# AdaLN Mamba-2 block: chunked scan, gated output, sign-weight feed-forward, fp32

A Trainium2 kernel in Tile, and a series of changes to it. Each change is traced through the code, then its result is given.

The kernel walks 64 units, one per half `h` (8), chunk `c` (2) and group pair `gp` (4), in a step loop that also runs the functions filed in `steps`. Front functions normalise, project and convolve each half, writing `B`, `C`, `xs`, `z`, `st` and the padded `xpads`. Each of steps 0 to 63 runs the filed functions, then `burst` and `stage2` for the current unit, then any `ahead` units of `POST`, then `stage0` and `stage1` for the unit two places on, if there is one. Four `decays` buffers rotate by pairs, and `ahead` can also use the freed `win` columns. `tail1`, `tail2` and `tail3` apply the output projection, second norm and feed-forward per chunk and store to `out`; tracked tile accesses supply the semaphores that order the engines.

## The inputs

The reference program's inputs, by name, type and shape:

~~~text
L0_attn_input_: float32 [4, 512, 512]
L0_attn_in_proj_w: float32 [3136, 512]
L0_attn_conv1d_weight: float32 [2048, 1, 4]
L0_attn_conv1d_bias: float32 [2048]
L0_attn_z_bias: float32 [1024]
L0_attn_D: float32 [64]
L0_attn_out_proj_w: float32 [512, 1024]
L0_ffn_weight: float32 [512, 512]
L0_ffn_bias: float32 [512]
L0_c: float32 [4, 512]
L0_wmod: float32 [512, 3072]
~~~

## The kernel

This version passes the check below.

~~~python
from contextlib import ExitStack
from functools import partial
import numpy as np
import concourse.bass as bass
import concourse.tile as tile
from concourse import mybir
from concourse._compat import with_exitstack
from concourse.masks import make_identity
F32 = mybir.dt.float32
AF = mybir.ActivationFunctionType
ALU = mybir.AluOpType
AX = mybir.AxisListType
PSUM = bass.MemoryType.PSUM
P = 128
B, L, DM = 4, 512, 512
DI, NS, NG, NH = 1024, 64, 8, 64
HD = DI // NH
HPG = NH // NG
KS = 4
NCONV = DI + 2 * NG * NS
PROJ = NCONV + DI + NH
CH = 128
T = 256
NHALF = B * L // T
HPB = L // T
NK = DM // P
NKI = DI // P
EPS = 1e-5
SERIES = [1.0 / k for k in range(17, 1, -2)]
@with_exitstack
def adaln_mamba_block(
    ctx: ExitStack,
    tc: tile.TileContext,
    x: bass.AP,
    w_inT: bass.AP,
    conv_w: bass.AP,
    conv_b: bass.AP,
    z_b: bass.AP,
    d_skip: bass.AP,
    w_outT: bass.AP,
    ffn_w: bass.AP,
    ffn_b: bass.AP,
    cT: bass.AP,
    w_mod: bass.AP,
    out: bass.AP,
):
    nc = tc.nc
    mm = nc.tensor.matmul
    def bc(ap, n):
        return ap.unsqueeze(2).to_broadcast([ap.shape[0], ap.shape[1], n])
    def bc_mid(ap, n):
        return ap.unsqueeze(1).to_broadcast([ap.shape[0], n, ap.shape[1]])
    keep = ctx.enter_context(tc.tile_pool(name="keep", bufs=1))
    dram = ctx.enter_context(tc.tile_pool(name="dram", bufs=1, space=bass.MemoryType.DRAM))
    ps = ctx.enter_context(tc.tile_pool(name="ps", bufs=5, space=PSUM))
    wk = ctx.enter_context(tc.tile_pool(name="wk", bufs=2))
    xs_of = {}
    def load_x(h, queue=nc.sync):
        tiles = []
        for j in range(2):
            xt = wk.tile([P, DM], F32, tag="xa", name=f"x_{h}_{j}", bufs=3)
            queue.dma_start(xt, x[h * T + j * CH : h * T + (j + 1) * CH, :])
            tiles.append(xt)
        xs_of[h] = tiles
    ct = keep.tile([P, NK, B], F32, name="ct")
    nc.sync.dma_start(ct, cT)
    load_x(0, nc.scalar)
    ident = keep.tile([P, P], F32, name="ident")
    make_identity(nc, ident)
    ones = keep.tile([P, P], F32, name="ones")
    nc.gpsimd.memset(ones, 1.0)
    upto = keep.tile([P, P], F32, name="upto")
    nc.gpsimd.affine_select(
        out=upto, in_=ones, compare_op=ALU.is_ge, fill=0.0, base=0,
        pattern=[[1, P]], channel_multiplier=-1,
    )
    mhalf = keep.tile([P, 2], F32, name="mhalf")
    nc.gpsimd.memset(mhalf, -0.5)
    NXP = 4
    xpads = []
    for i in range(NXP):
        xp = keep.tile([P, 2, 2 * HPG * 2 * HD], F32, name=f"xpad{i}")
        nc.gpsimd.memset(xp, 0.0)
        xpads.append(xp)
    NE = 4
    decays = []
    for i in range(NE):
        et = keep.tile([P, HPG, CH], F32, name=f"decay{i}")
        nc.gpsimd.memset(et[CH // 2 :, :, 0 : CH // 2], 0.0)
        decays.append(et)
    win = keep.tile([P, NK, PROJ], F32, name="win")
    wout = keep.tile([P, NKI, DM], F32, name="wout")
    bwT = keep.tile([P, NK, DM], F32, name="bwT")
    modT = keep.tile([P, 4, NK, B], F32, name="modT")
    gate_d = dram.tile([B, 3, DM], F32, name="gate_d")
    sums_d = dram.tile([NHALF, 2, NH, CH], F32, name="sums_d")
    e_d = dram.tile([NHALF, 2, NH, CH], F32, name="e_d")
    r_d = dram.tile([NHALF, NH, 2, CH], F32, name="r_d")
    w_in_v = w_inT.rearrange("(k p) e -> p k e", p=P)
    def load_win(lo, hi, after=None):
        d = nc.sync.dma_start(win[:, :, lo:hi], w_in_v[:, :, lo:hi])
        if after is not None:
            tc.add_manual_dep(
                d.ins, after, mybir.DependencyInfo(mybir.DependencyClass.Sync, mybir.DependencyReason.DATA)
            )
    wm_v = w_mod.rearrange("(k p) e -> p k e", p=P)
    wms = {}
    def load_wm(t6, tiles):
        for k in range(NK):
            wms[t6, k] = tiles[k]
            last = nc.sync.dma_start(tiles[k], wm_v[:, k, t6 * DM : (t6 + 1) * DM])
        return last.ins.name
    def wm_tiles(t6, tag, bufs):
        return [wk.tile([P, DM], F32, tag=tag, name=f"wm{t6}_{k}", bufs=bufs) for k in range(NK)]
    wm1 = load_wm(1, wm_tiles(1, "z", 6))
    wm0 = load_wm(0, wm_tiles(0, "xs", 4))
    load_win(NCONV + DI, PROJ, wm1)
    load_win(DI, DI + NS * NG // 2, wm1)
    cw = keep.tile([P, NCONV // P, KS], F32, name="cw")
    nc.sync.dma_start(cw, conv_w)
    cb = keep.tile([P, NCONV // P], F32, name="cb")
    nc.sync.dma_start(cb, conv_b)
    zb = keep.tile([P, NKI], F32, name="zb")
    nc.sync.dma_start(zb, z_b)
    dsk = keep.tile([P, 1], F32, name="dsk")
    for c in range(2):
        nc.sync.dma_start(dsk[c * NH : (c + 1) * NH, :], d_skip.unsqueeze(1))
    load_win(DI + NS * NG, NCONV - NS * NG // 2, wm0)
    load_win(0, DI // 2)
    load_win(NCONV, NCONV + DI // 2)
    load_win(DI + NS * NG // 2, DI + NS * NG)
    load_win(NCONV - NS * NG // 2, NCONV)
    load_wm(2, [wout[:, k] for k in range(NK)])
    load_win(DI // 2, DI)
    load_wm(5, [wout[:, NK + k] for k in range(NK)])
    load_win(NCONV + DI // 2, NCONV + DI)
    sc = keep.tile([P, NK, 32], F32, name="sc")
    nc.vector.memset(sc, 0.0)
    ch = keep.tile([P, NK, B], F32, name="ch")
    th0 = keep.tile([P, NK, B], F32, name="th0")
    nc.vector.tensor_scalar(ch, ct, 0.5, None, ALU.mult)
    nc.scalar.activation(th0, ch, AF.Tanh)
    nc.vector.scalar_tensor_tensor(sc[:, :, 0:B], th0, 1.0, ch, ALU.add, ALU.mult)
    sel = keep.tile([P, B], F32, name="sel")
    nc.vector.tensor_add(sel, ident[:, 0:B], ident[:, 32 : 32 + B])
    for k in range(2, NK):
        nc.vector.tensor_add(sel, sel, ident[:, 32 * k : 32 * k + B])
    def scale_small():
        for v in (cw, cb, zb):
            nc.vector.tensor_scalar(v, v, 0.5, None, ALU.mult)
    def first_cols(t6, slot):
        pg = ps.tile([P, DM], F32, tag="mm", name=f"pg{t6}")
        for k in range(NK):
            mm(pg[32 * k : 32 * k + 32, :], sc[:, k, :], wms[t6, k], start=True, stop=True)
        row = wk.tile([P, DM], F32, tag="h2", name=f"row{t6}")
        nc.vector.tensor_copy(row, pg)
        pm = ps.tile([P, NK, B], F32, tag="mm", name=f"pm{t6}")
        for dt in range(NK):
            mm(pm[:, dt, :], row[:, dt * P : (dt + 1) * P], sel, start=True, stop=True)
        nc.vector.tensor_scalar(modT[:, slot], pm, 1.0 if t6 in (1, 4) else 0.0, None, ALU.add)
    def mod_row(t6):
        pg = ps.tile([B, DM], F32, tag="mm", name=f"pg{t6}")
        for k in range(NK):
            mm(pg, sc[:, k, 0:B], wms[t6, k], start=(k == 0), stop=(k == NK - 1))
        return pg
    def mod_cols(t6, slot):
        pg = mod_row(t6)
        row = wk.tile([B, DM], F32, tag="h2", name=f"row{t6}")
        nc.vector.tensor_scalar(row, pg, 1.0 if t6 in (1, 4) else 0.0, None, ALU.add)
        pm = ps.tile([P, NK, B], F32, tag="mm", name=f"pm{t6}")
        for dt in range(NK):
            nc.tensor.transpose(pm[:, dt, :], row[:, dt * P : (dt + 1) * P], ident[:B, :B])
        nc.vector.tensor_copy(modT[:, slot], pm)
    def gate_row(t6, res):
        pg = mod_row(t6)
        g = wk.tile([B, DM], F32, tag="t", name=f"g{t6}", bufs=1)
        sg = wk.tile([B, DM], F32, tag="h2", name=f"sg{t6}")
        ab = wk.tile([B, DM], F32, tag="h2", name=f"ab{t6}")
        nc.vector.tensor_copy(g, pg)
        nc.vector.tensor_scalar(sg, g, 0.0, 2.0, ALU.is_ge, ALU.mult)
        nc.vector.scalar_tensor_tensor(ab, g, -1.0, g, ALU.mult, ALU.max)
        nc.vector.tensor_scalar(ab, ab, 0.25, None, ALU.max)
        nc.vector.scalar_tensor_tensor(res, sg, -1.0, ab, ALU.add, ALU.mult)
    def gates_out():
        grow = wk.tile([B, 3, DM], F32, tag="gates", name="grow", bufs=1)
        brow = wk.tile([B, DM], F32, tag="th", name="brow")
        nc.sync.dma_start(brow, ffn_b.partition_broadcast(B))
        gate_row(2, grow[:, 0, :])
        gate_row(5, grow[:, 1, :])
        nc.vector.tensor_mul(grow[:, 2, :], grow[:, 1, :], brow)
        nc.sync.dma_start(gate_d, grow)
    def late_mod():
        load_wm(4, [bwT[:, k] for k in range(NK)])
        mod_cols(4, 3)
        load_wm(3, [bwT[:, k] for k in range(NK)])
        mod_cols(3, 2)
    def load_wout():
        nc.sync.dma_start(wout, w_outT.rearrange("(k p) e -> p k e", p=P))
    sws = {}
    def signs(o):
        fw = wk.tile([P, DM], F32, tag="h2", name=f"fw{o}")
        nc.sync.dma_start(fw, ffn_w[o * P : (o + 1) * P, :])
        alpha = wk.tile([P, 1], F32, tag="rs1", name=f"alpha{o}")
        nc.vector.tensor_reduce(alpha, fw, AX.X, ALU.add, apply_absolute_value=True)
        nc.vector.tensor_scalar(alpha, alpha, 1.0 / DM, None, ALU.mult)
        sw = wk.tile([P, DM], F32, tag="CB"[o % 2], name=f"sw{o}", bufs=3)
        nc.vector.tensor_scalar(sw, fw, 0.0, 2.0, ALU.is_ge, ALU.mult)
        nc.vector.tensor_scalar(sw, sw, -1.0, alpha, ALU.add, ALU.mult)
        nc.vector.tensor_sub(sw, sw, fw)
        nc.vector.tensor_add(sw, sw, fw)
        sws[o] = sw
    def turned_signs(h, o):
        sw = sws.pop(o)
        pt = ps.tile([P, NK, P], F32, tag="mm", name=f"pbw{o}")
        for i in range(NK):
            nc.tensor.transpose(pt[:, i, :], sw[:, i * P : (i + 1) * P], ident)
        nc.scalar.copy(bwT[:, :, o * P : (o + 1) * P], pt)
    def layer_norm(tiles, name, into=None):
        n = len(tiles)
        st = wk.tile([P, n, 6], F32, tag=f"st{n}", name=f"st_{name}")
        mv = wk.tile([P, n, 2], F32, tag=f"mv{n}", name=f"mv_{name}")
        rs = wk.tile([P, n], F32, tag=f"rs{n}", name=f"rs_{name}")
        for j, t in enumerate(tiles):
            nc.vector.bn_stats(st[:, j, :], t)
            nc.vector.bn_aggr(mv[:, j, :], st[:, j, :])
        nc.vector.tensor_scalar(rs, mv[:, :, 1], EPS, None, ALU.add)
        nc.gpsimd.tensor_tensor(rs, rs, mhalf[:, :n], ALU.pow)
        for j, t in enumerate(tiles):
            nc.vector.tensor_scalar(
                into[j], t, mv[:, j, 0:1], rs[:, j : j + 1], ALU.subtract, ALU.mult
            )
    H = [dict(B={}, C={}, xt={}, xs={}, bt={}, z={}) for _ in range(NHALF)]
    def f_norm(h):
        H[h]["xn"] = xs_of.pop(h)
        layer_norm(H[h]["xn"], f"a{h}", H[h]["xn"])
    def f_hT(h):
        b = h // HPB
        hT = wk.tile([P, NK, KS - 1 + T], F32, tag="hT", name=f"hT_{h}")
        if h % HPB == 0:
            nc.gpsimd.memset(hT[:, :, 0 : KS - 1], 0.0)
        else:
            nc.gpsimd.tensor_copy(hT[:, :, 0 : KS - 1], H[h - 1]["hT"][:, :, T:])
        for d2 in range(NK // 2):
            pt = ps.tile([P, 2, T], F32, tag="mm", name=f"phT_{h}_{d2}")
            for q in range(2):
                dt = 2 * d2 + q
                for j in range(2):
                    nc.tensor.transpose(
                        pt[:, q, j * CH : (j + 1) * CH], H[h]["xn"][j][:, dt * P : (dt + 1) * P], ident
                    )
            for q in range(2):
                dt = 2 * d2 + q
                nc.scalar.activation(
                    hT[:, dt, KS - 1 :], pt[:, q, :], AF.Identity,
                    bias=modT[:, 0, dt, b : b + 1], scale=modT[:, 1, dt, b : b + 1],
                )
        H[h]["hT"] = hT
    def f_dt(h):
        hT = H[h]["hT"]
        def small(tag, bufs=1):
            return wk.tile([P, CH], F32, tag=tag, name=f"{tag}_{h}", bufs=bufs)
        pa = ps.tile([P, CH], F32, tag="mm", name=f"pa_{h}")
        for k in range(NK):
            for c in range(2):
                mm(pa[c * NH : (c + 1) * NH, :], win[:, k, NCONV + DI :],
                   hT[:, k, KS - 1 + c * CH : KS - 1 + (c + 1) * CH], start=(k == 0), stop=(k == NK - 1))
        u, r, q, dt, relu = (small(n) for n in ("du", "dr", "dq", "da", "dl"))
        nc.vector.tensor_scalar(relu, pa, 0.0, None, ALU.max)
        nc.scalar.activation(u, pa, AF.Abs)
        nc.scalar.activation(u, u, AF.Exp, scale=-1.0)
        nc.vector.tensor_scalar(r, u, 2.0, None, ALU.add)
        nc.vector.reciprocal(r, r)
        nc.vector.tensor_mul(u, u, r)
        nc.vector.tensor_mul(q, u, u)
        nc.vector.tensor_scalar(dt, q, SERIES[0], None, ALU.mult)
        for cf in SERIES[1:]:
            nc.vector.scalar_tensor_tensor(dt, dt, cf, q, ALU.add, ALU.mult)
        nc.vector.scalar_tensor_tensor(dt, dt, 1.0, u, ALU.add, ALU.mult)
        nc.vector.scalar_tensor_tensor(dt, dt, 2.0, relu, ALU.mult, ALU.add)
        up = relu
        nc.vector.tensor_tensor_scan(up, ones, dt, 0.0, ALU.mult, ALU.add)
        sh = small("sh", 2)
        nc.vector.tensor_scalar(sh, up, up[:, CH // 2 - 1 : CH // 2], None, ALU.subtract)
        nc.sync.dma_start(sums_d[h].rearrange("c h s -> (c h) s"), sh)
        es = small("es", 2)
        nc.scalar.activation(es, up, AF.Exp, scale=-1.0)
        nc.sync.dma_start(e_d[h].rearrange("c h s -> (c h) s"), es)
        ntot = wk.tile([P, 1], F32, tag="ntot", name=f"ntot_{h}", bufs=1)
        nc.vector.tensor_scalar(ntot, up[:, CH - 1 : CH], -1.0, None, ALU.mult)
        ed = u
        nc.scalar.activation(ed, up, AF.Exp, bias=ntot)
        dg = q
        nc.vector.tensor_scalar(dg, ident, es[:, CH - 1 : CH], None, ALU.mult)
        nc.vector.reciprocal(r, dt)
        nc.vector.tensor_scalar(r, r, dsk, None, ALU.mult)
        for c in range(2):
            nc.sync.dma_start(r_d[h, :, c, :], r[c * NH : (c + 1) * NH, :])
        H[h].update(turn=(sh, ed, dg))
    def f_turned_sums(h):
        sh, ed, dg = H[h].pop("turn")
        pn = ps.tile([P, 2 * P + NH], F32, tag="mm", name=f"pn_{h}")
        nc.tensor.transpose(pn[:, 0:P], sh, ident)
        nc.tensor.transpose(pn[:, P : 2 * P], ed, ident)
        for r in range(2):
            mm(pn[r * NS : (r + 1) * NS, 2 * P :], ones[:, 0:NS],
               dg.rearrange("p (j r h) -> p j r h", r=2, h=HPG)[:, :, r, :], start=True, stop=True)
        st = wk.tile([P, 2 * P + NH], F32, tag="st", name=f"st_{h}")
        nc.scalar.copy(st, pn)
        H[h].update(
            st=st[:, 0:P], ed=st[:, P : 2 * P], dec=st[:, 2 * P :].rearrange("p (j h) -> p j h", h=HPG)
        )
    def proj(pm, h, col, lo):
        for k in range(NK):
            last = mm(pm, win[:, k, col : col + P], H[h]["hT"][:, k, lo:], start=(k == 0), stop=(k == NK - 1))
        return last.ins
    def conv_pair(h, t0, name, dst=None):
        u = wk.tile([P, 2, T], F32, tag="u", name=f"u_{name}_{h}", bufs=4)
        for j in range(2):
            t = t0 + j
            pm = ps.tile([P, KS - 1 + T], F32, tag="mm", name=f"pp_{name}{j}_{h}")
            H[h]["last"] = proj(pm, h, t * P, 0)
            nc.scalar.activation(
                u[:, j, :], pm[:, KS - 1 :], AF.Identity, bias=cb[:, t : t + 1], scale=cw[:, t, KS - 1 : KS]
            )
            for k in range(KS - 1):
                nc.vector.scalar_tensor_tensor(
                    u[:, j, :], pm[:, k : k + T], cw[:, t, k : k + 1], u[:, j, :], ALU.mult, ALU.add
                )
        th = wk.tile([P, 2, T], F32, tag="th", name=f"th_{name}_{h}")
        nc.scalar.activation(th, u, AF.Tanh)
        nc.vector.scalar_tensor_tensor(u if dst is None else dst, th, 1.0, u, ALU.add, ALU.mult)
        return u
    def to_tokens(src, name):
        pt = ps.tile([P, 2, 2, P], F32, tag="mm", name=f"pt_{name}")
        for c in range(2):
            for j in range(2):
                nc.tensor.transpose(pt[:, c, j, :], src[:, j, c * CH : (c + 1) * CH], ident)
        return pt
    def f_B(h, q):
        t = wk.tile([P, 2, T], F32, tag="B", name=f"B_{h}_{q}", bufs=3)
        conv_pair(h, DI // P + 2 * q, f"B{q}", t)
        H[h]["B"][q] = t
    def f_C(h, q):
        t = wk.tile([P, 2, T], F32, tag="C", name=f"C_{h}_{q}", bufs=3)
        conv_pair(h, (DI + NG * NS) // P + 2 * q, f"C{q}", t)
        H[h]["C"][q] = t
    def f_Bt(h, q):
        pt = to_tokens(H[h]["B"][q], f"bt_{h}_{q}")
        dst = wk.tile([P, 2, 2, P], F32, tag="bt", name=f"bt_{h}_{q}", bufs=3)
        nc.scalar.copy(dst, pt)
        H[h]["bt"][q] = dst
    def f_x(h, j):
        H[h]["xc", j] = conv_pair(h, 2 * j, f"x{j}")
    def f_xt(h, j):
        xc = H[h].pop(("xc", j))
        pt = to_tokens(xc, f"xt_{h}_{j}")
        xp = xpads[(4 * h + j) % NXP]
        nc.scalar.copy(
            xp.rearrange("p c (i q e) -> p (c i) q e", q=4, e=HD)[:, :, 0:4:3, :],
            pt.rearrange("p c j (i q e) -> p (c j i) q e", q=2, e=HD),
        )
        H[h]["xt"][j] = xp
        rr = wk.tile([P, 2, T], F32, tag="rr", name=f"rr_{h}_{j}")
        for r in range(2):
            lo = (2 * j + r) * HPG
            nc.sync.dma_start(
                rr[:, r, :],
                r_d[h, lo : lo + HPG].rearrange("h c s -> h (c s)").unsqueeze(1).to_broadcast([HPG, HD, T]),
            )
        xs = wk.tile([P, 2, T], F32, tag="xs", name=f"xs_{h}_{j}", bufs=4)
        nc.gpsimd.tensor_tensor(xs, xc, rr, ALU.mult)
        H[h]["xs"][j] = xs
    def f_z(h, j):
        pm = ps.tile([P, 2, T], F32, tag="mm", name=f"pp_z{j}_{h}")
        for q in range(2):
            H[h]["last"] = proj(pm[:, q, :], h, NCONV + (2 * j + q) * P, KS - 1)
        u = wk.tile([P, 2, T], F32, tag="u", name=f"uz_{h}_{j}", bufs=4)
        for q in range(2):
            nc.scalar.activation(
                u[:, q, :], pm[:, q, :], AF.Identity, bias=zb[:, 2 * j + q : 2 * j + q + 1], scale=0.5
            )
        th = wk.tile([P, 2, T], F32, tag="th", name=f"thz_{h}_{j}")
        nc.scalar.activation(th, u, AF.Tanh)
        z = wk.tile([P, 2, T], F32, tag="z", name=f"z_{h}_{j}", bufs=6)
        nc.vector.scalar_tensor_tensor(z, th, 1.0, u, ALU.add, ALU.mult)
        H[h]["z"][j] = z
    NP = NG // 2
    HPP = 2 * HPG
    states = {}
    U0, U1, G = {}, {}, {}
    n_decay = [0]
    def is_first(h, c):
        return h % HPB == 0 and c == 0
    def load_sums(h, c, gp, ets):
        for r, et in enumerate(ets):
            lo = (2 * gp + r) * HPG
            src = sums_d[h, c, lo : lo + HPG, :]
            mid_z = CH // 2
            nc.sync.dma_start(et[0:mid_z], src.partition_broadcast(mid_z))
            nc.sync.dma_start(et[mid_z:, :, mid_z:], src[:, mid_z:].partition_broadcast(mid_z))
    def exps(h, c, gp, ets):
        hd0 = c * NH + gp * HPP
        for r in range(2):
            for i in range(HPG):
                hd = hd0 + r * HPG + i
                nc.scalar.activation(
                    ets[r][:, i, :], ets[r][:, i, :], AF.Exp, bias=H[h]["st"][:, hd : hd + 1], scale=-1.0
                )
    def own_decays():
        n_decay[0] += 2
        return [decays[(n_decay[0] - 2 + r) % NE] for r in range(2)]
    wfree = [
        win[:, k, lo : lo + HPG * CH].rearrange("p (h s) -> p h s", s=CH) for lo in (DI, 0) for k in range(NK)
    ]
    AHEAD = {}
    def ahead(h, c, gp, n=None):
        ets = own_decays() if n is None else wfree[2 * n : 2 * n + 2]
        load_sums(h, c, gp, ets)
        exps(h, c, gp, ets)
        AHEAD[h, c, gp] = ets
    def stage0(h, c, gp):
        n = f"{h}_{c}_{gp}"
        ets = AHEAD.get((h, c, gp))
        if ets is None:
            ets = own_decays()
            load_sums(h, c, gp, ets)
        e = None
        if not is_first(h, c):
            e = wk.tile([P, 2, CH], F32, tag="e", name=f"e_{n}")
            for r in range(2):
                lo = (2 * gp + r) * HPG
                nc.sync.dma_start(
                    e[:, r, :],
                    e_d[h, c, lo : lo + HPG, :].unsqueeze(1).to_broadcast([HPG, HD, CH]),
                )
        U0[h, c, gp] = (ets, e)
    def glued(products):
        first = products[0]()
        with tc.issue_after(first.ins), tc.high_priority(offset=1000):
            for product in products[1:]:
                product()
    def by_rows(gy, slot, h, c, gp, stationary):
        return [
            partial(
                mm, gy[:, r, slot, :], stationary[part],
                H[h]["C"][gp // 2][part, gp % 2, c * CH : (c + 1) * CH], start=True, stop=True,
            )
            for r, part in enumerate((slice(0, NS), slice(NS, P)))
        ]
    def burst(old, new):
        gy = ps.tile([P, 2, 4, CH], F32, tag="gy", bufs=1, name="gy_" + "_".join(map(str, old or new)))
        products = []
        if old is not None:
            h, c, gp = old
            k = (h % HPB) * 2 + c
            if k > 0:
                products += by_rows(gy, 1, h, c, gp, states[h // HPB, k][:, gp, :])
                G[old, 1] = gy
        if new is not None:
            h, c, gp = new
            products += by_rows(gy, 0, h, c, gp, H[h]["B"][gp // 2][:, gp % 2, c * CH : (c + 1) * CH])
            G[new, 0] = gy
        glued(products)
    def stage1(h, c, gp):
        n = f"{h}_{c}_{gp}"
        ets, e = U0.pop((h, c, gp))
        gm = wk.tile([P, 2, CH], F32, tag="gm", name=f"gm_{n}", bufs=3)
        nc.vector.tensor_mul(gm, G.pop(((h, c, gp), 0))[:, :, 0, :], bc_mid(upto, 2))
        if (h, c, gp) not in AHEAD:
            exps(h, c, gp, ets)
        for r in range(2):
            nc.vector.scalar_tensor_tensor(
                ets[r], ets[r], 1.0, bc_mid(gm[:, r, :], HPG), ALU.min, ALU.mult
            )
        U1[h, c, gp] = (ets, e)
    def stage2(h, c, gp):
        n = f"{h}_{c}_{gp}"
        k = (h % HPB) * 2 + c
        b = h // HPB
        ets, e = U1.pop((h, c, gp))
        hd0 = c * NH + gp * HPP
        xp = H[h]["xt"][gp][:, c, :]
        xg = xp.rearrange("p (j q e) -> p j q e", q=4, e=HD)[:, :, 0:4:3, :]
        def by_head(v):
            return v.rearrange("p (j q) -> p j q", q=2).unsqueeze(3).to_broadcast([P, HPG, 2, HD])
        py = ps.tile([P, 2, CH], F32, tag="y", bufs=1, name=f"py_{n}")
        for r in range(2):
            glued([
                partial(
                    mm, py[32 * j : 32 * j + 32, r, :],
                    xp[:, r * 2 * P + 32 * (2 * j + q) : r * 2 * P + 32 * (2 * j + q) + 32],
                    ets[r][:, 2 * j + q, :], start=(q == 0), stop=(q == 1),
                )
                for q in range(2) for j in range(HPG // 2)
            ])
        cs = slice(c * CH, (c + 1) * CH)
        zg = H[h]["z"][gp][:, :, cs]
        xs = H[h]["xs"][gp][:, :, cs]
        t = wk.tile([P, 2, CH], F32, tag="gm", name=f"yt_{n}", bufs=3)
        ew = nc.vector if h == NHALF - 1 and c == 1 else nc.gpsimd
        if k > 0:
            nc.vector.tensor_mul(t, G.pop(((h, c, gp), 1))[:, :, 1, :], e)
            if ew is nc.vector:
                ew.tensor_add(t, t, xs)
                ew.tensor_add(t, py, t)
            else:
                nc.vector.tensor_add(t, py, t)
                ew.tensor_add(t, t, xs)
        else:
            nc.vector.tensor_add(t, py, xs)
        ew.tensor_mul(zg, t, zg)
        if k < HPB * 2 - 1:
            if gp == 0:
                states[b, k + 1] = wk.tile([P, NP, P], F32, tag="S", name=f"S_{b}_{k + 1}")
            new = states[b, k + 1][:, gp, :]
            xd = wk.tile([P, HPG, 2, HD], F32, tag="xd", name=f"xd_{n}")
            nc.gpsimd.tensor_tensor(xd, xg, by_head(H[h]["ed"][:, hd0 : hd0 + HPP]), ALU.mult)
            xd2 = xd.rearrange("p j q e -> p (j q e)")
            pst = ps.tile([P, P], F32, tag="mm", name=f"pst_{n}")
            bt = H[h]["bt"][gp // 2][:, c, gp % 2, :]
            for r in range(2):
                mm(pst[r * NS : (r + 1) * NS, :], bt[:, r * NS : (r + 1) * NS], xd2[:, r * P : (r + 1) * P],
                   start=True, stop=True)
            if k == 0:
                nc.vector.tensor_copy(new, pst)
            else:
                nc.gpsimd.tensor_tensor(
                    new.rearrange("p (h e) -> p h e", e=HD),
                    states[b, k][:, gp, :].rearrange("p (h e) -> p h e", e=HD),
                    bc(H[h]["dec"][:, c * NP + gp, :], HD), ALU.mult,
                )
                nc.vector.tensor_add(new, new, pst)
    gates = {}
    def load_gates(b):
        gt = wk.tile([P, 3, DM], F32, tag="gates", name=f"gates_{b}", bufs=1)
        nc.sync.dma_start(gt, gate_d[b].partition_broadcast(P))
        gates[b] = gt
    tails = {}
    def load_res(h, c):
        xr = wk.tile([P, DM], F32, tag="xa", name=f"xr_{h}_{c}", bufs=3)
        nc.sync.dma_start(xr, x[h * T + c * CH : h * T + (c + 1) * CH, :])
        tails[h, c] = xr
    def tail1(h, c):
        b = h // HPB
        x2 = tails[h, c]
        po = ps.tile([P, DM], F32, tag="mm", name=f"po_{h}_{c}")
        for g in range(NKI):
            last_po = mm(po, H[h]["z"][g // 2][:, g % 2, c * CH : (c + 1) * CH], wout[:, g, :],
                         start=(g == 0), stop=(g == NKI - 1))
        t = wk.tile([P, DM], F32, tag="t", name=f"t_{h}_{c}", bufs=1)
        nc.vector.tensor_mul(t, po, gates[b][:, 0, :])
        nc.vector.tensor_add(x2, x2, t)
        layer_norm([x2], f"f{h}_{c}", [t])
        nc.gpsimd.tensor_add(x2, x2, gates[b][:, 2, :])
        tails[h, c] = (x2, t)
        if (h, c) == (NHALF - 1, 1):
            with tc.issue_after(last_po.ins):
                tail3(h, 0)
    def tail2(h, c):
        b = h // HPB
        x2, xn = tails[h, c]
        pt = ps.tile([P, NK, CH], F32, tag="mm", name=f"ph2_{h}_{c}")
        h2 = wk.tile([P, NK, CH], F32, tag="h2", name=f"h2_{h}_{c}")
        for dt in range(NK):
            nc.tensor.transpose(pt[:, dt, :], xn[:, dt * P : (dt + 1) * P], ident)
        for dt in range(NK):
            nc.scalar.activation(
                h2[:, dt, :], pt[:, dt, :], AF.Identity,
                bias=modT[:, 2, dt, b : b + 1], scale=modT[:, 3, dt, b : b + 1],
            )
        tails[h, c] = (x2, h2)
    def tail3(h, c):
        b = h // HPB
        x2, h2 = tails.pop((h, c))
        parts = 2 if (h, c) == (NHALF - 1, 1) else 1
        n = DM // parts
        for i in range(parts):
            pf = ps.tile([P, n], F32, tag="mm", name=f"pf{i}_{h}_{c}")
            cols = slice(i * n, (i + 1) * n)
            for k in range(NK):
                mm(pf, h2[:, k, :], bwT[:, k, cols], start=(k == 0), stop=(k == NK - 1))
            o = wk.tile([P, n], F32, tag="h2", name=f"o{i}_{h}_{c}")
            nc.vector.tensor_mul(o, pf, gates[b][:, 1, cols])
            nc.vector.tensor_add(o, o, x2[:, cols])
            nc.sync.dma_start(out[h * T + c * CH : h * T + (c + 1) * CH, cols], o)
    def behind(h, f, *args):
        with tc.issue_after(H[h]["last"]):
            f(h, *args)
    FRONT = [
        (1, load_x, ()), (2, f_norm, ()), (3, f_hT, ()), (3, f_dt, ()),
        (4, f_B, (0,)), (4, f_C, (0,)), (5, f_x, (0,)), (5, f_x, (1,)), (5, behind, (f_turned_sums,)), (5, behind, (f_Bt, 0)),
        (6, f_B, (1,)), (6, behind, (f_xt, 0)), (6, f_C, (1,)), (6, behind, (f_xt, 1)),
        (7, f_x, (2,)), (7, behind, (f_Bt, 1)), (7, f_x, (3,)),
        (8, f_z, (0,)), (8, behind, (f_xt, 2)), (8, f_z, (1,)), (8, behind, (f_xt, 3)),
        (9, f_z, (2,)), (10, f_z, (3,)),
    ]
    def first_mod(h):
        first_cols(1, 1)
        first_cols(0, 0)
        scale_small()
    FIRST = [
        (-1, first_mod, ()), (-1, f_norm, ()), (-1, f_hT, ()), (-1, f_dt, ()), (-1, f_B, (0,)), (-1, f_C, (0,)), (-1, f_x, (0,)),
        (-1, f_turned_sums, ()), (-1, f_Bt, (0,)), (-1, f_x, (1,)), (-1, behind, (f_xt, 0)),
        (-1, f_z, (0,)), (-1, behind, (f_xt, 1)),
        (0, f_B, (1,)), (0, f_C, (1,)), (0, f_z, (1,)), (0, behind, (f_Bt, 1)),
        (1, f_x, (2,)), (1, f_x, (3,)), (1, f_z, (2,)), (1, behind, (f_xt, 2)),
        (2, f_z, (3,)), (2, behind, (f_xt, 3)),
    ]
    SECOND = [
        (0, load_x, ()), (1, f_norm, ()), (2, f_hT, ()), (2, f_dt, ()), (2, f_B, (0,)), (3, f_C, (0,)), (3, f_x, (0,)),
        (4, f_x, (1,)), (4, behind, (f_turned_sums,)), (4, behind, (f_Bt, 0)),
        (5, f_B, (1,)), (5, behind, (f_xt, 0)),
    ]
    SECOND += FRONT[FRONT.index((6, f_C, (1,))) :]
    NU = 2 * NP
    steps = {}
    def at(step, f, *args):
        steps.setdefault(step, []).append((f, args))
    for h in range(NHALF):
        for step, f, args in (FIRST, SECOND)[h] if h < 2 else FRONT:
            at(max(0, h - 1) * NU + step, f, h, *args)
        if h % HPB == 0:
            at(h * NU + 3, load_gates, h // HPB)
        if h == 0:
            at(0, gates_out)
            at(1, late_mod)
            at(1, load_wout)
            for o in range(NK):
                at(o // 2, signs, o)
                at(o // 2 + 1, behind, 0, turned_signs, o)
    for h in range(NHALF):
        for c in range(2):
            end = h * NU + (c + 1) * NP
            at(end - 1, load_res, h, c)
            at(end, tail1, h, c)
            at(end + 1, tail2, h, c)
            if (h, c) != (NHALF - 1, 0):
                at(end + 2, tail3, h, c)
    POST = {}
    h = NHALF - 1
    for u, (step, *free) in enumerate(((-2,), (-1,), (-1, 0), (0, 1), (0, 2), (1, 3), (1,), (2,))):
        POST.setdefault(h * NU + step, []).append((h, u // NP, u % NP, *free))
    units = [(h, c, gp) for h in range(NHALF) for c in range(2) for gp in range(NP)]
    for step in range(-1, max(steps) + 1):
        for f, args in steps.get(step, []):
            f(*args)
        new = units[step + 2 : step + 3] if step >= 0 else units[0:2]
        if step < 0:
            for unit in new:
                burst(None, unit)
                stage0(*unit)
                stage1(*unit)
        elif step < len(units):
            if new or not is_first(*units[step][:2]):
                burst(units[step], new[0] if new else None)
            stage2(*units[step])
            for unit in POST.get(step, []):
                ahead(*unit)
            for unit in new:
                stage0(*unit)
                stage1(*unit)
_OUT = ((B, L, DM), np.float32)
def kernel(
    L0_attn_input_, L0_attn_in_proj_w, L0_attn_conv1d_weight, L0_attn_conv1d_bias, L0_attn_z_bias,
    L0_attn_D, L0_attn_out_proj_w, L0_ffn_weight, L0_ffn_bias, L0_c, L0_wmod,
):
    import concourse.bacc as bacc
    from concourse.bass_utils import run_bass_kernel_spmd
    def cols(v):
        v = np.asarray(v)
        v = v.reshape(v.shape[0] // P, P, *v.shape[1:])
        return np.ascontiguousarray(v.swapaxes(0, 1))
    ins = {
        "x": np.ascontiguousarray(np.asarray(L0_attn_input_).reshape(B * L, DM)),
        "w_inT": np.ascontiguousarray(np.asarray(L0_attn_in_proj_w).T),
        "conv_w": cols(np.asarray(L0_attn_conv1d_weight).reshape(NCONV, KS)),
        "conv_b": cols(L0_attn_conv1d_bias),
        "z_b": cols(L0_attn_z_bias),
        "d_skip": np.ascontiguousarray(L0_attn_D),
        "w_outT": np.ascontiguousarray(np.asarray(L0_attn_out_proj_w).T),
        "ffn_w": np.ascontiguousarray(L0_ffn_weight),
        "ffn_b": np.ascontiguousarray(L0_ffn_bias),
        "cT": cols(np.asarray(L0_c).T),
        "w_mod": np.ascontiguousarray(L0_wmod),
    }
    nc = bacc.Bacc("TRN2", target_bir_lowering=False, num_devices=1)
    aps = [
        nc.dram_tensor(f"in_{k}", v.shape, mybir.dt.from_np(v.dtype), kind="ExternalInput").ap()
        for k, v in ins.items()
    ]
    shape, dtype = _OUT
    res = nc.dram_tensor("res", (B * L, DM), mybir.dt.from_np(np.dtype(dtype)), kind="ExternalOutput").ap()
    with tile.TileContext(nc) as tc:
        adaln_mamba_block(tc, *aps, res)
    r = run_bass_kernel_spmd(nc, [{f"in_{k}": v for k, v in ins.items()}], core_ids=[0])
    return r.results[0]["res"].reshape(shape)
~~~

## The check

Each version is built for the chip and then run in the instruction-level simulator with its race detector on. The run must end, and the outputs must be finite and agree with the reference within bounds. A version can fail by a data race (a PSUM bank conflict among them), a semaphore race, a deadlock, NaN or inf, wrong values, a read of memory that it has not written, or a refusal by the build. The simulator fills memory that was never written with NaN and refuses most reads of bytes that still belong to an earlier tile. Tile gives a tile its slot at its first write; tiles of one tag take their slots in the order in which the code first writes them, while other ready work may be reordered; a deadlock over slots is found when the kernel is built.

## Change 1, to the kernel above

~~~diff
--- before.py
+++ after.py
@@ -545,17 +545,14 @@
         x2 = tails[h, c]
         po = ps.tile([P, DM], F32, tag="mm", name=f"po_{h}_{c}")
         for g in range(NKI):
-            last_po = mm(po, H[h]["z"][g // 2][:, g % 2, c * CH : (c + 1) * CH], wout[:, g, :],
-                         start=(g == 0), stop=(g == NKI - 1))
+            mm(po, H[h]["z"][g // 2][:, g % 2, c * CH : (c + 1) * CH], wout[:, g, :],
+               start=(g == 0), stop=(g == NKI - 1))
         t = wk.tile([P, DM], F32, tag="t", name=f"t_{h}_{c}", bufs=1)
         nc.vector.tensor_mul(t, po, gates[b][:, 0, :])
         nc.vector.tensor_add(x2, x2, t)
         layer_norm([x2], f"f{h}_{c}", [t])
         nc.gpsimd.tensor_add(x2, x2, gates[b][:, 2, :])
         tails[h, c] = (x2, t)
-        if (h, c) == (NHALF - 1, 1):
-            with tc.issue_after(last_po.ins):
-                tail3(h, 0)
     def tail2(h, c):
         b = h // HPB
         x2, xn = tails[h, c]
@@ -654,8 +651,6 @@
             if new or not is_first(*units[step][:2]):
                 burst(units[step], new[0] if new else None)
             stage2(*units[step])
-            for unit in POST.get(step, []):
-                ahead(*unit)
             for unit in new:
                 stage0(*unit)
                 stage1(*unit)
~~~

The change drops the `tail3(h, 0)` call inside `tail1`, along with `last_po`, and drops the loop that ran `ahead` for the units in `POST`. Two things are to be checked: whether every `(h, c)` still reaches one `tail3` so that all rows of `out` are written, and whether the units listed in `POST` get their `decays` loaded in `stage0` and exponentiated in `stage1`.

`NHALF` is 8, so sixteen `(h, c)` pairs pass through the scheduling loop. The guard `if (h, c) != (NHALF - 1, 0):` still stands over `at(end + 2, tail3, h, c)`, so fifteen pairs get an entry. Pair (7, 0) had its call only in `tail1(7, 1)` at step 64, as `tail3(h, 0)`, and that line is deleted. `tail1` at step 60 and `tail2` at step 61 still run for it, and `tails[7, 0]` is then never popped. The only store to `out` is in `tail3`, so rows 1792 to 1919, positions 256 to 383 of batch 3, are never stored.

With the `POST` loop gone, `AHEAD` stays empty. `stage0` gets `None`, calls `own_decays` and `load_sums`, and `stage1` passes `not in AHEAD` and calls `exps`. Each of the eight units of half 7 is loaded once and exponentiated once, so this place holds.

The 128 unwritten rows keep the simulator's NaN fill, and the output is not finite.

Verdict: it produces NaN or inf.

Result: the version produced NaN or inf.

~~~text
output 0 (4, 512, 512): relative error nan (under 2e-2 is asked for); farthest at (3, 256, 0): nan for 0.32983121275901794; 65536 of 1048576 elements are not finite
~~~

## Change 2, to the kernel above

~~~diff
--- before.py
+++ after.py
@@ -545,17 +545,14 @@
         x2 = tails[h, c]
         po = ps.tile([P, DM], F32, tag="mm", name=f"po_{h}_{c}")
         for g in range(NKI):
-            last_po = mm(po, H[h]["z"][g // 2][:, g % 2, c * CH : (c + 1) * CH], wout[:, g, :],
-                         start=(g == 0), stop=(g == NKI - 1))
+            mm(po, H[h]["z"][g // 2][:, g % 2, c * CH : (c + 1) * CH], wout[:, g, :],
+               start=(g == 0), stop=(g == NKI - 1))
         t = wk.tile([P, DM], F32, tag="t", name=f"t_{h}_{c}", bufs=1)
         nc.vector.tensor_mul(t, po, gates[b][:, 0, :])
         nc.vector.tensor_add(x2, x2, t)
         layer_norm([x2], f"f{h}_{c}", [t])
         nc.gpsimd.tensor_add(x2, x2, gates[b][:, 2, :])
         tails[h, c] = (x2, t)
-        if (h, c) == (NHALF - 1, 1):
-            with tc.issue_after(last_po.ins):
-                tail3(h, 0)
     def tail2(h, c):
         b = h // HPB
         x2, xn = tails[h, c]
@@ -634,12 +631,10 @@
             at(end - 1, load_res, h, c)
             at(end, tail1, h, c)
             at(end + 1, tail2, h, c)
-            if (h, c) != (NHALF - 1, 0):
-                at(end + 2, tail3, h, c)
-    POST = {}
+            at(end + (4 if (h, c) == (NHALF - 1, 0) else 2), tail3, h, c)
     h = NHALF - 1
     for u, (step, *free) in enumerate(((-2,), (-1,), (-1, 0), (0, 1), (0, 2), (1, 3), (1,), (2,))):
-        POST.setdefault(h * NU + step, []).append((h, u // NP, u % NP, *free))
+        at(h * NU + step, ahead, h, u // NP, u % NP, *free)
     units = [(h, c, gp) for h in range(NHALF) for c in range(2) for gp in range(NP)]
     for step in range(-1, max(steps) + 1):
         for f, args in steps.get(step, []):
@@ -654,8 +649,6 @@
             if new or not is_first(*units[step][:2]):
                 burst(units[step], new[0] if new else None)
             stage2(*units[step])
-            for unit in POST.get(step, []):
-                ahead(*unit)
             for unit in new:
                 stage0(*unit)
                 stage1(*unit)
~~~

The change schedules `ahead` through `at`, so it runs before the step's `stage2`, and schedules `tail3` of `(NHALF - 1, 0)` at `end + 4` instead of inside `tail1`. Two things are to be checked: whether that `tail3` finds its `h2` and `x2` tiles still held, and whether the `decays` that `own_decays` hands to `ahead` are no longer needed by a unit awaiting `stage2`.

For (7, 0) `end` is 60, so `tail2` runs at step 61 and `tail3` at step 64. Tag `h2` has two slots, and its next tiles after `h2_7_0` are the `o` of that `tail3` and `h2_7_1` at step 65. `xr_7_0`, loaded at step 59 in the three slots of `xa`, is followed only by `xr_7_1`. Both operands are still held.

`own_decays` serves two of four buffers per unit. By step 54 it has served units 0 to 55, so `ahead(7, 0, 0)` for unit 56 receives `decays[0]` and `decays[1]`. Those hold unit 54, (6, 1, 2), and `steps` entries run before `stage2(*units[step])`. `load_sums` and `exps` overwrite them before the `py` matmuls. Step 55 does the same to unit 55 with the other pair.

`py` now reads exponentials that met neither `ALU.min` nor `gm`. Below the diagonal they are exp of positive sums over up to 64 tokens, so they can be very large. Through `z` and `po` these large values reach `bn_stats` into `st_f6_1` in `tail1(6, 1)`, where overflow likely gives inf.

Verdict: it produces NaN or inf.

Result: the version produced NaN or inf.

~~~text
NonfiniteError: st_f6_1_7234 has 172 nonfinite elements, 22.395833333333336%
~~~

## Change 3, to the kernel above

~~~diff
--- before.py
+++ after.py
@@ -654,8 +654,6 @@
             if new or not is_first(*units[step][:2]):
                 burst(units[step], new[0] if new else None)
             stage2(*units[step])
-            for unit in POST.get(step, []):
-                ahead(*unit)
             for unit in new:
                 stage0(*unit)
                 stage1(*unit)
~~~

The change removes the loop that called `ahead` for the units in `POST` after `stage2`, leaving the definitions in place. Two things are to be checked: whether `stage0` and `stage1` load and exponentiate the decays of every unit once when `AHEAD` stays empty, and whether `own_decays` hands out only `decays` buffers whose earlier unit has been through `stage2`.

`AHEAD` is filled only inside `ahead`, which nothing calls now. For all 64 units `AHEAD.get((h, c, gp))` returns `None`, so `stage0` calls `own_decays` and `load_sums`, and `stage1` finds the key absent and calls `exps` once. The quadrant that `load_sums` skips starts at 0 from the memset. `exps` overwrites it, `ALU.min` bounds it by 1.0, and `gm`, zero there through `upto`, returns it to 0 for the next use.

`n_decay[0]` grows by 2 per unit and `NE` is 4, so unit `u` holds `decays[2u % 4]` and the one after it, and unit `u + 2` is the next holder. Units 0 and 1 take all four at step -1. At step `u` the code traces `stage2(*units[step])` before `stage0` of `units[step + 2]`, so the `py` reads precede the new loads and the tracked accesses keep them in that order.

`tail1(7, 1)` still calls `tail3(h, 0)`, so all sixteen row blocks of `out` are stored.

Verdict: it passes the check.

Result: the version passed the check.

## Change 4, on top of change 3

~~~diff
--- before.py
+++ after.py
@@ -391,39 +391,21 @@
     n_decay = [0]
     def is_first(h, c):
         return h % HPB == 0 and c == 0
-    def load_sums(h, c, gp, ets):
-        for r, et in enumerate(ets):
+    def stage0(h, c, gp):
+        n = f"{h}_{c}_{gp}"
+        ets = []
+        for r in range(2):
+            et = decays[n_decay[0] % NE]
+            n_decay[0] += 1
             lo = (2 * gp + r) * HPG
             src = sums_d[h, c, lo : lo + HPG, :]
             mid_z = CH // 2
-            nc.sync.dma_start(et[0:mid_z], src.partition_broadcast(mid_z))
+            nc.sync.dma_start(
+                et[0:mid_z].rearrange("p h s -> p (h s)"),
+                src.rearrange("h s -> (h s)").partition_broadcast(mid_z),
+            )
             nc.sync.dma_start(et[mid_z:, :, mid_z:], src[:, mid_z:].partition_broadcast(mid_z))
-    def exps(h, c, gp, ets):
-        hd0 = c * NH + gp * HPP
-        for r in range(2):
-            for i in range(HPG):
-                hd = hd0 + r * HPG + i
-                nc.scalar.activation(
-                    ets[r][:, i, :], ets[r][:, i, :], AF.Exp, bias=H[h]["st"][:, hd : hd + 1], scale=-1.0
-                )
-    def own_decays():
-        n_decay[0] += 2
-        return [decays[(n_decay[0] - 2 + r) % NE] for r in range(2)]
-    wfree = [
-        win[:, k, lo : lo + HPG * CH].rearrange("p (h s) -> p h s", s=CH) for lo in (DI, 0) for k in range(NK)
-    ]
-    AHEAD = {}
-    def ahead(h, c, gp, n=None):
-        ets = own_decays() if n is None else wfree[2 * n : 2 * n + 2]
-        load_sums(h, c, gp, ets)
-        exps(h, c, gp, ets)
-        AHEAD[h, c, gp] = ets
-    def stage0(h, c, gp):
-        n = f"{h}_{c}_{gp}"
-        ets = AHEAD.get((h, c, gp))
-        if ets is None:
-            ets = own_decays()
-            load_sums(h, c, gp, ets)
+            ets.append(et)
         e = None
         if not is_first(h, c):
             e = wk.tile([P, 2, CH], F32, tag="e", name=f"e_{n}")
@@ -466,9 +448,13 @@
         ets, e = U0.pop((h, c, gp))
         gm = wk.tile([P, 2, CH], F32, tag="gm", name=f"gm_{n}", bufs=3)
         nc.vector.tensor_mul(gm, G.pop(((h, c, gp), 0))[:, :, 0, :], bc_mid(upto, 2))
-        if (h, c, gp) not in AHEAD:
-            exps(h, c, gp, ets)
+        hd0 = c * NH + gp * HPP
         for r in range(2):
+            for i in range(HPG):
+                hd = hd0 + r * HPG + i
+                nc.scalar.activation(
+                    ets[r][:, i, :], ets[r][:, i, :], AF.Exp, bias=H[h]["st"][:, hd : hd + 1], scale=-1.0
+                )
             nc.vector.scalar_tensor_tensor(
                 ets[r], ets[r], 1.0, bc_mid(gm[:, r, :], HPG), ALU.min, ALU.mult
             )
@@ -500,12 +486,8 @@
         ew = nc.vector if h == NHALF - 1 and c == 1 else nc.gpsimd
         if k > 0:
             nc.vector.tensor_mul(t, G.pop(((h, c, gp), 1))[:, :, 1, :], e)
-            if ew is nc.vector:
-                ew.tensor_add(t, t, xs)
-                ew.tensor_add(t, py, t)
-            else:
-                nc.vector.tensor_add(t, py, t)
-                ew.tensor_add(t, t, xs)
+            nc.vector.tensor_add(t, py, t)
+            ew.tensor_add(t, t, xs)
         else:
             nc.vector.tensor_add(t, py, xs)
         ew.tensor_mul(zg, t, zg)
@@ -545,17 +527,14 @@
         x2 = tails[h, c]
         po = ps.tile([P, DM], F32, tag="mm", name=f"po_{h}_{c}")
         for g in range(NKI):
-            last_po = mm(po, H[h]["z"][g // 2][:, g % 2, c * CH : (c + 1) * CH], wout[:, g, :],
-                         start=(g == 0), stop=(g == NKI - 1))
+            mm(po, H[h]["z"][g // 2][:, g % 2, c * CH : (c + 1) * CH], wout[:, g, :],
+               start=(g == 0), stop=(g == NKI - 1))
         t = wk.tile([P, DM], F32, tag="t", name=f"t_{h}_{c}", bufs=1)
         nc.vector.tensor_mul(t, po, gates[b][:, 0, :])
         nc.vector.tensor_add(x2, x2, t)
         layer_norm([x2], f"f{h}_{c}", [t])
         nc.gpsimd.tensor_add(x2, x2, gates[b][:, 2, :])
         tails[h, c] = (x2, t)
-        if (h, c) == (NHALF - 1, 1):
-            with tc.issue_after(last_po.ins):
-                tail3(h, 0)
     def tail2(h, c):
         b = h // HPB
         x2, xn = tails[h, c]
@@ -572,17 +551,13 @@
     def tail3(h, c):
         b = h // HPB
         x2, h2 = tails.pop((h, c))
-        parts = 2 if (h, c) == (NHALF - 1, 1) else 1
-        n = DM // parts
-        for i in range(parts):
-            pf = ps.tile([P, n], F32, tag="mm", name=f"pf{i}_{h}_{c}")
-            cols = slice(i * n, (i + 1) * n)
-            for k in range(NK):
-                mm(pf, h2[:, k, :], bwT[:, k, cols], start=(k == 0), stop=(k == NK - 1))
-            o = wk.tile([P, n], F32, tag="h2", name=f"o{i}_{h}_{c}")
-            nc.vector.tensor_mul(o, pf, gates[b][:, 1, cols])
-            nc.vector.tensor_add(o, o, x2[:, cols])
-            nc.sync.dma_start(out[h * T + c * CH : h * T + (c + 1) * CH, cols], o)
+        pf = ps.tile([P, DM], F32, tag="mm", name=f"pf_{h}_{c}")
+        for k in range(NK):
+            mm(pf, h2[:, k, :], bwT[:, k, :], start=(k == 0), stop=(k == NK - 1))
+        o = wk.tile([P, DM], F32, tag="h2", name=f"o_{h}_{c}")
+        nc.vector.tensor_mul(o, pf, gates[b][:, 1, :])
+        nc.vector.tensor_add(o, o, x2)
+        nc.sync.dma_start(out[h * T + c * CH : h * T + (c + 1) * CH, :], o)
     def behind(h, f, *args):
         with tc.issue_after(H[h]["last"]):
             f(h, *args)
~~~

The change folds the load and exponential helpers into `stage0` and `stage1`, uses one add order in `stage2`, makes `tail3` a single full-width pass, and removes the `tail3` call from `tail1`. Two things are to be checked: whether the flattened view of `et[0:mid_z]` receives the same `sums_d` elements as before, and whether `tail3` is still called for every `(h, c)`.

`src` is `sums_d[h, c, lo : lo + HPG, :]`, eight rows of 128 contiguous values. Flattened by `"h s -> (h s)"`, element (h, s) sits at 128h + s. `et[0:mid_z]` flattened by `"p h s -> p (h s)"` puts (h, s) at the same 128h + s in each of 64 partitions. Every element lands where the three-dimensional copy put it, so this place holds.

`tail3` is filed by `at(end + 2, tail3, h, c)` under `if (h, c) != (NHALF - 1, 0):`, which covers fifteen of the sixteen pairs. In the version it starts from, pair (7, 0) got its call from `tail3(h, 0)` in `tail1(7, 1)` at step 64. That call is removed and the guard is kept. `tail2(7, 0)` at step 61 leaves its tiles in `tails`, where nothing pops them.

Only `tail3` stores to `out`. Rows 1792 to 1919, which are positions 256 to 383 of batch 3, are never written. They keep the simulator's NaN fill, so the output is not finite.

Verdict: it produces NaN or inf.

Result: the version produced NaN or inf.

~~~text
output 0 (4, 512, 512): relative error nan (under 2e-2 is asked for); farthest at (3, 256, 0): nan for 0.3298313021659851; 65536 of 1048576 elements are not finite
~~~
